# A change to a kernel

A Trainium2 kernel in raw Bass. Each change is traced through the code before it is run; then its result is given, and at the end why.

## The inputs

From the reference program:

~~~python
kernel_name = 'mk_flamingo_gated_d1_seqx_r4_79ccb0'
~~~

The reference program's inputs, by name, type and shape:

~~~text
x: float32 [16, 256, 512]
ctx_512: float32 [16, 256, 128]
g_xattn: float32 [1]
g_ffn: float32 [1]
L0_xattn_Wq: float32 [512, 512]
L0_xattn_Wkv_expand: float32 [1024, 128]
L0_xattn_Wout: float32 [512, 512]
L0_ffn_w_gate: float32 [1408, 512]
L0_ffn_w_up: float32 [1408, 512]
L0_ffn_w_down: float32 [512, 1408]
L0_ffn_up_reorder_index: int32 [512]
L0_ffn_down_reorder_index: int32 [1408]
~~~

## The kernel

This version passes the check below. Parts that the changes do not touch are left out, as marked.

~~~python
from contextlib import ExitStack
import concourse.bass as bass
from concourse import mybir
P = 128
FP8_MAX = 448.0
ROUND_FLOOR = 1.5 * 2.0**-6
ROUND_LIFT = 2.0**20
LN_EPS = 1e-5
MASKED = -3.3e38
F32 = mybir.dt.float32
BF16 = mybir.dt.bfloat16
ALU = mybir.AluOpType
ACT = mybir.ActivationFunctionType
AX = mybir.AxisListType
def gated_block_kernel(nc, x, ctx_in, g_x, g_f, w_q, w_kv, w_out, w_gate, w_up, w_down, down_index, out):
    NB, S, H = x.shape
    L = ctx_in.shape[2]
    I = w_gate.shape[0]
    HD = 32
    NH = H // HD
    TT = S // P
    KT = H // P
    IT = I // P
    G = P // HD
    NC = NH // 2
    HL = H + L
    SCALE = float(HD) ** -0.5
    assert (TT, L, KT * P, IT * P) == (2, P, H, I) and KT == 4 and G == 4
    CHUNKS = [(c, min(c + 512, I)) for c in range(0, I, 512)]
    CF = len(CHUNKS)
    NF = TT * CF
    RING = 6
    UNITS = [(j, i, min(2, IT - i)) for j in range(2) for i in range(0, IT, 2)] + [(2, m, 1) for m in range(KT)]
    NU = len(UNITS)
    SLOTS = 4
    ROUNDS = {(-1, "x"): (0, 1, 2), (-1, "k"): (3,), (-1, "v"): (4, 5), (0, "x"): (6, 7), (0, "k"): (8,), (0, "q"): (9,),
              (0, "m"): (10, 11), (0, "e"): (12, 13), (0, "s"): (14,), (0, "v"): (15,), (0, "end"): (16,)}
    SPREADS = {(0, "m"): (0, 1, 2), (0, "v"): (3, 4, 5), (0, "end"): (6,)}
    with ExitStack() as stack:
        def sb(name, shape, dt=F32):
            return stack.enter_context(nc.sbuf_tensor(name, shape, dt))
        def sem(name):
            return stack.enter_context(nc.semaphore(name))
        att = [stack.enter_context(nc.psum_tensor(f"att{i}", [P, 1024], F32)) for i in range(2)]
        wk = [stack.enter_context(nc.psum_tensor(f"wk{i}", [P, 512], F32)) for i in range(2)]
        ff = [stack.enter_context(nc.psum_tensor(f"ff{i}", [P, 512], F32)) for i in range(2)]
        ident = sb("ident", [P, P])
        identb = sb("identb", [P, P], BF16)
        minus_identb = sb("minus_identb", [P, P], BF16)
        ones = sb("ones", [P, P])
        causal4 = sb("causal4", [P, 4, P], BF16)
        pick = sb("pick", [P, KT, HD])
        minus_half = sb("minus_half", [P, TT])
        gates = sb("gates", [1, 2])
        tanh_g = sb("tanh_g", [P, 2])
        index = sb("index", [P, IT], mybir.dt.int32)
        WqTh = sb("WqTh", [P, KT, H], BF16)
        WqTl = sb("WqTl", [P, KT, H], BF16)
        WkvTh = sb("WkvTh", [P, 2 * H], BF16)
        WkvTl = sb("WkvTl", [P, 2 * H], BF16)
        WoTh = sb("WoTh", [P, KT, H], BF16)
        WoTl = sb("WoTl", [P, KT, H], BF16)
        WgT = sb("WgT", [P, KT, I], BF16)
        WuT = sb("WuT", [P, KT, I], BF16)
        WdT = sb("WdT", [P, IT, H], BF16)
        wscale = sb("wscale", [P, 3, IT])
        wmax = sb("wmax", [P, 3, IT])
        winv = sb("winv", [P, 3, IT])
        wmult = sb("wmult", [P, 3, IT])
        wlift = sb("wlift", [P, 3, IT])
        gate_scale = sb("gate_scale", [P, I])
        up_scale = sb("up_scale", [P, I])
        down_scale = sb("down_scale", [P, H])
        xin = sb("xin", [P, TT, H])
        cin = sb("cin", [P, TT, L])
        bn = sb("bn", [P, TT, 6])
        mv = sb("mv", [P, TT, 2])
        var_eps = sb("var_eps", [P, TT])
        rstd = sb("rstd", [P, TT])
        mean_minus = sb("mean_minus", [P, TT])
        shift = sb("shift", [P, TT])
        xcat = sb("xcat", [P, TT, 2 * HL], BF16)
        xT = sb("xT", [P, 2 * (KT + 1), S], BF16)
        xTh, cTh, xTl, cTl = xT[:, 0:KT, :], xT[:, KT, :], xT[:, KT + 1:2 * KT + 1, :], xT[:, 2 * KT + 1, :]
        kh = sb("kh", [P, KT, S], BF16)
        kl = sb("kl", [P, KT, S], BF16)
        qh = sb("qh", [P, KT, S], BF16)
        ql = sb("ql", [P, KT, S], BF16)
        V = sb("V", [P, TT, H])
        Q4 = [sb(f"Q4_{i}", [P, NH, S], BF16) for i in range(2)]
        K4 = [sb(f"K4_{i}", [P, NH, S], BF16) for i in range(2)]
        mx = sb("mx", [P, NH, TT])
        m_parts = sb("m_parts", [P, 3, TT * NH], BF16)
        m_rest = sb("m_rest", [P, TT * NH])
        mT = sb("mT", [3 * TT * NH, P], BF16)
        PT = sb("PT", [P, RING, 768])
        rsum = sb("rsum", [P, S])
        R = sb("R", [P, KT, S])
        oh = sb("oh", [P, KT, S], BF16)
        ol = sb("ol", [P, KT, S], BF16)
        x1 = [sb(f"x1_{i}", [P, TT, H]) for i in range(2)]
        bn2 = sb("bn2", [P, TT, 6])
        mv2 = sb("mv2", [P, TT, 2])
        var_eps2 = sb("var_eps2", [P, TT])
        rstd2 = sb("rstd2", [P, TT])
        mean_minus2 = sb("mean_minus2", [P, TT])
        amax = sb("amax", [P, TT])
        ainv = sb("ainv", [P, TT])
        xmult = sb("xmult", [P, TT])
        xlift = sb("xlift", [P, TT])
        sx = sb("sx", [P, TT])
        tm = sb("tm", [P, TT])
        tinv = sb("tinv", [P, TT])
        tmult = sb("tmult", [P, TT])
        tlift = sb("tlift", [P, TT])
        st = sb("st", [P, TT])
        SLOT = max(2 * H, I)
        room = sb("room", [P, SLOTS * SLOT + SLOTS * SLOT // 2 + 1024])
        carved = [0]
        def carve(a, n, dt=F32):
            words = a * n * (2 if dt == BF16 else 4) // 4
            at, carved[0] = carved[0], carved[0] + words
            part = room[:, at:at + words]
            part = part.bitcast(dt) if dt == BF16 else part
            return part.rearrange("p (a n) -> p a n", a=a)
        raw_w = carve(SLOTS, SLOT)
        q_w = carve(SLOTS, SLOT, BF16)
        diag = carve(2, 512)
        carved[0] = 0
        T = carve(TT, I)
        gs = carve(3, 512)
        qt = carve(TT, I, BF16)
        qx = carve(TT, H, BF16)
        qxT = carve(KT, S, BF16)
        qtT = carve(IT, S, BF16)
        cx = gs
        raw_q = PT[:, :, :].rearrange("p c n -> p (c n)")[:, 0:KT * H].rearrange("p (m h) -> p m h", m=KT)
        raw_o = PT[:, :, :].rearrange("p c n -> p (c n)")[:, KT * H:2 * KT * H].rearrange("p (m h) -> p m h", m=KT)
        raw_kv = R[:, :, :].rearrange("p t h -> p (t h)").rearrange("p (m l) -> p m l", l=L)
        s_gates = sem("gates_in")
        s_index = sem("index_in")
        s_kv_in, s_q_in, s_o_in = sem("w_kv_in"), sem("w_q_in"), sem("w_out_in")
        s_unit = [sem(f"unit_in{u}") for u in range(NU)]
        x_in, c_in, x1_in = sem("x_in"), sem("c_in"), sem("x1_in")
        k_stacked, q_stacked, m_stacked = sem("k_stacked"), sem("q_stacked"), sem("m_stacked")
        xT_in = sem("xT_in")
        qxT_in = [sem(f"qxT_in{t}") for t in range(TT)]
        qtT_in = [sem(f"qtT_in{t}") for t in range(TT)]
        w_in = [sem(f"w_in{u}") for u in range(NU)]
        stored = sem("stored")
        s_const = sem("const")
        gates_spread, gates_done = sem("gates_spread"), sem("gates_done")
        aw_turned, aw_high, aw_low = sem("aw_turned"), sem("aw_high"), sem("aw_low")
        w_scales, w_lifted, w_floor, w_sum, w_round = sem("w_scales"), sem("w_lifted"), sem("w_floor"), sem("w_sum"), sem("w_round")
        w_round_dve = sem("w_round_dve")
        diag_done, ws_made, ws_done = sem("diag_done"), sem("ws_made"), sem("ws_done")
        dve_own, pool_own = sem("dve_own"), sem("pool_own")
        mean1_done, shift_done, xn_done = sem("mean1_done"), sem("shift_done"), sem("xn_done")
        xh_done, xl_done, ch_done, cl_done = sem("xh_done"), sem("xl_done"), sem("ch_done"), sem("cl_done")
        k_made, kh_done, k_less, kl_done = sem("k_made"), sem("kh_done"), sem("k_less"), sem("kl_done")
        q_made, qh_done, q_less, ql_done = sem("q_made"), sem("qh_done"), sem("q_less"), sem("ql_done")
        v_made, v_done = sem("v_made"), sem("v_done")
        s_made, max_done, parts_done = sem("s_made"), sem("max_done"), sem("parts_done")
        mT_turned, mT_done = sem("mT_turned"), sem("mT_done")
        st_made, exp_done, cut_done = sem("st_made"), sem("exp_done"), sem("cut_done")
        group_made, rsum_done = sem("group_made"), sem("rsum_done")
        on_done, oh_done, ol_done, wo_made = sem("on_done"), sem("oh_done"), sem("ol_done"), sem("wo_made")
        x1_done = sem("x1_done")
        mean2_done, rstd2_done, cx_done = sem("mean2_done"), sem("rstd2_done"), sem("cx_done")
        xlift_done, absx_done, floorx_done, qx_done = sem("xlift_done"), sem("absx_done"), sem("floorx_done"), sem("qx_done")
        gate_made, gs_done, silu_done, slw_done = sem("gate_made"), sem("gs_done"), sem("silu_done"), sem("slw_done")
        up_made, t_done, tlift_done = sem("up_made"), sem("t_done"), sem("tlift_done")
        absT_done, floorT_done, qt_done = sem("absT_done"), sem("floorT_done"), sem("qt_done")
        down_made, y_done, o_added = sem("down_made"), sem("y_done"), sem("o_added")
        N_CONST_FIRST = 3
        N_CONST = 13 + KT + 1
        def raw_tile(u, n):
            width = H if UNITS[u][0] < 2 else I
            return raw_w[:, u % SLOTS, n * width:(n + 1) * width]
        def q_tile(u, n):
            width = H if UNITS[u][0] < 2 else I
            return q_w[:, u % SLOTS, n * width:(n + 1) * width]
        def all_tiles(w, u):
            j, _, k = UNITS[u]
            return w[:, u % SLOTS, 0:k * (H if j < 2 else I)]
        def rounded_by_dve(u):
            return UNITS[u][0] == 2
        N_POOL_ROUNDED = sum(1 for u in range(NU) if UNITS[u][0] < 2)
        LAST_UNIT = [max(u for u in range(NU) if UNITS[u][0] == j) for j in range(3)]
        def place(head):
            return head % G * KT + head // G
        def flat2(t, j):
            return t[:, 2 * j:2 * j + 2, :].rearrange("p k s -> p (k s)")
        def tok(t):
            return slice(t * P, (t + 1) * P)
        def chunk(n):
            return n // CF, slice(*CHUNKS[n % CF])
        def width(n):
            return CHUNKS[n % CF][1] - CHUNKS[n % CF][0]
        def spread_width(m):
            return width(m) if m < 2 * CF else H
        def gate_bank(n):
            return (ff[0], wk[0])[n % 2][:, 0:width(n)]
        def up_bank(n):
            return (ff[1], wk[1])[n % 2][:, 0:width(n)]
        def stages():
            for k in range(NB + 1):
                yield k, *[i if 0 <= i < NB else None for i in (k, k + 1, k + 2, k + 3, k - 1)]
        k_bank = (wk[0], ff[0])
# ... lines 210 to 216 left out
        def _(sp):
            def load_x(b):
                if b:
                    sp.wait_ge(xl_done, 2 * b)
                sp.dma_start(xin[:, :, :], x[b].rearrange("(t p) h -> p t h", p=P)).then_inc(x_in, 16)
                if b:
                    sp.wait_ge(cl_done, b)
                sp.dma_start(cin[:, :, :], ctx_in[b].rearrange("(t p) l -> p t l", p=P)).then_inc(c_in, 16)
            def load_x1(b):
                if b >= 2:
                    sp.wait_ge(stored, 16 * (b - 1))
                sp.dma_start(x1[b % 2][:, :, :], x[b].rearrange("(t p) h -> p t h", p=P)).then_inc(x1_in, 16)
            def turn_x(b):
                sp.wait_ge(xl_done, 2 * b + 2)
                sp.wait_ge(cl_done, b + 1)
                if b:
                    sp.wait_ge(v_made, 2 * b)
                for t in range(TT):
                    sp.dma_start_transpose(xT[:, :, tok(t)], xcat[:, t, :]).then_inc(xT_in, 16)
# ... lines 236 to 250 left out
            def turn_weights(n):
                u = n - 1
                if not 0 <= u < NU:
                    return
                j, i, k = UNITS[u]
                if rounded_by_dve(u):
                    sp.wait_ge(w_round_dve, u - N_POOL_ROUNDED + 1)
                else:
                    sp.wait_ge(w_round, u + 1)
                for m in range(k):
                    dst = WdT[:, :, tok(i)] if j == 2 else (WgT, WuT)[j][:, :, tok(i + m)]
                    sp.dma_start_transpose(dst, q_tile(u, m)).then_inc(w_in[u], 16)
            def rounds(k, where):
                for n in ROUNDS.get((k, where), ()):
                    turn_weights(n)
# ... lines 266 to 281 left out
            for k, a, p, l, n, b in stages():
                rounds(k, "x")
                if b is not None:
# ... lines 285 to 287 left out
                    for t in range(TT):
                        sp.wait_ge(qx_done, TT * b + t + 1)
                        sp.dma_start_transpose(qxT[:, :, tok(t)], qx[:, t, :]).then_inc(qxT_in[t], 16)
                rounds(k, "k")
                if p is not None:
# ... lines 293 to 310 left out
                if b is not None:
                    sp.wait_ge(o_added, TT * b + TT)
                    sp.dma_start(out[b].rearrange("(t p) h -> p t h", p=P), x1[b % 2][:, :, :]).then_inc(stored, 16)
                rounds(k, "end")
            sp.wait_ge(stored, 16 * NB)
        @block.gpsimd
        def _(pool):
            own = 0
            n_const = 0
            def const(instruction):
                nonlocal n_const
                instruction.then_inc(s_const, 1)
                n_const += 1
                pool.wait_ge(s_const, n_const)
            def unit(m, one):
                const(pool.memset(m[:, :], 0.0))
                const(pool.affine_select(out=m[:, :], in_=m[:, :], compare_op=ALU.not_equal, fill=one,
                                         base=0, pattern=[[-1, P]], channel_multiplier=1))
            unit(ident, 1.0)
            const(pool.memset(ones[:, :], 1.0))
            assert n_const == N_CONST_FIRST
            pool.dma_start(index[:, :], down_index.rearrange("(i p) -> p i", p=P), allow_slow_non_contiguous=True)\
# ... lines 333 to 359 left out
            def weight_round(n):
                u = n - 1
                if 0 <= u < NU and not rounded_by_dve(u):
                    pool.wait_ge(w_sum, u + 1)
                    pool.tensor_tensor(all_tiles(q_w, u), all_tiles(raw_w, u), all_tiles(q_w, u), ALU.subtract).then_inc(w_round, 1)
                if 0 <= u and u + SLOTS < NU:
                    gather(u + SLOTS)
            def rounds(k, where):
                for n in ROUNDS.get((k, where), ()):
                    weight_round(n)
            def norm1_scales(b):
                nonlocal own
                pool.wait_ge(mean1_done, b + 1)
                if b:
                    pool.wait_ge(xn_done, 2 * b)
                pool.tensor_scalar(var_eps[:, :], mv[:, :, 1], LN_EPS, None, ALU.add).then_inc(pool_own, 1)
                own += 1
                pool.wait_ge(pool_own, own)
                pool.tensor_tensor(rstd[:, :], var_eps[:, :], minus_half[:, :], ALU.pow).then_inc(pool_own, 1)
                pool.tensor_scalar(mean_minus[:, :], mv[:, :, 0], -1.0, None, ALU.mult).then_inc(pool_own, 1)
                own += 2
                pool.wait_ge(pool_own, own)
                pool.tensor_tensor(shift[:, :], mean_minus[:, :], rstd[:, :], ALU.mult).then_inc(shift_done, 1)
            def low_x(b, t):
                pool.wait_ge(xn_done, 2 * b + t + 1)
                pool.wait_ge(xh_done, 2 * b + t + 1)
                pool.tensor_tensor(xcat[:, t, HL:HL + H], xin[:, t, :], xcat[:, t, 0:H], ALU.subtract).then_inc(xl_done, 1)
            def low_c(b):
                pool.wait_ge(ch_done, b + 1)
                pool.tensor_tensor(xcat[:, :, HL + H:2 * HL], cin[:, :, :], xcat[:, :, H:HL], ALU.subtract).then_inc(cl_done, 1)
            def up_scaled(b, n):
                pool.wait_ge(silu_done, NF * b + n + 1)
                if b == 0 and n < CF:
                    pool.wait_ge(ws_done, CF + n + 1)
                g = gs[:, n % 3, 0:width(n)]
                pool.tensor_tensor(g, g, up_scale[:, chunk(n)[1]], ALU.mult).then_inc(slw_done, 1)
            norm1_scales(0)
            pool.wait_ge(s_index, 16)
# ... lines 398 to 410 left out
            for k, a, p, l, n, b in stages():
                rounds(k, "x")
                if b is not None:
                    pool.wait_ge(mean2_done, 2 * b + 2)
                    pool.tensor_scalar(var_eps2[:, :], mv2[:, :, 1], LN_EPS, None, ALU.add).then_inc(pool_own, 1)
                    own += 1
                    pool.wait_ge(pool_own, own)
# ... lines 418 to 450 left out
                if b is not None:
                    for t in range(TT):
                        pool.wait_ge(y_done, TT * b + t + 1)
                        pool.tensor_tensor(x1[b % 2][:, t, :], T[:, t, 0:H], x1[b % 2][:, t, :], ALU.add).then_inc(o_added, 1)
                if n is not None:
                    norm1_scales(n)
# ... lines 457 to 461 left out
        def w_views(n):
            views = [*w_parts[n], ring[n % 4][:, :]]
            if n == 0 or 2 <= n < 6:
                views = [v.rearrange("p (g c j) -> p g j c", g=KT, j=G) for v in views[:2]] + \
                    [views[2].rearrange("p (g j c) -> p g j c", g=KT, j=G)]
            return views
        @block.tensor
        def _(pe):
            def products(out_ap, terms, fresh=True):
                for n, (lhs, rhs) in enumerate(terms):
                    last = pe.matmul(out_ap, lhs, rhs, start=(fresh and n == 0), stop=(n == len(terms) - 1),
                                     skip_group_check=not fresh)
                return last
            def less_high(bank, high):
                return pe.matmul(bank[:, 0:high.shape[-1]], minus_identb[:, :], high, start=False, stop=True,
                                 skip_group_check=True)
            def spread(m):
                pe.wait_ge(diag_done, m + 1)
                if m:
                    pe.wait_ge(ws_done, m)
                pe.matmul(ff[1][:, 0:spread_width(m)], ones[:, :], diag[:, m % 2, 0:spread_width(m)],
                          start=True, stop=True).then_inc(ws_made, 1)
            def spreads(k, where):
                for m in SPREADS.get((k, where), ()):
                    spread(m)
            def keys(b, j):
                if j == 0:
                    pe.wait_ge(xT_in, 32 * b + 32)
                    if b >= 2:
                        pe.wait_ge(x1_done, 2 * (b - 2) + 1)
                    elif b:
                        pe.wait_ge(ql_done, 2)
# ... lines 494 to 505 left out
            def keys_rest(b, j):
                pe.wait_ge(kh_done, 2 * b + j + 1)
                less_high(k_bank[j], flat2(kh, j)).then_inc(k_less, 1)
            def queries(b, j, half):
                if half == 0:
                    if j == 1:
                        pe.wait_ge(kl_done, 2 * b + 1)
                    elif b >= 2:
                        pe.wait_ge(x1_done, 2 * (b - 2) + 2)
                    elif b:
                        pe.wait_ge(ql_done, 1)
# ... lines 517 to 522 left out
            def queries_rest(b, j):
                pe.wait_ge(qh_done, 2 * b + j + 1)
                less_high(q_bank[j], flat2(qh, j)).then_inc(q_less, 1)
            def values(b):
                for t in range(TT):
                    if b:
                        pe.wait_ge(exp_done, NC * b - 1 + t)
                    products(v_bank[t], [(cTh[:, tok(t)], WkvTh[:, H:]), (cTh[:, tok(t)], WkvTl[:, H:]),
                                         (cTl[:, tok(t)], WkvTh[:, H:])]).then_inc(v_made, 1)
# ... lines 532 to 566 left out
            def probabilities(c, h, t):
                w = PT[:, c % RING, :]
                return w[:, h * S:(h + 1) * S] if t == 0 else w[:, tok(4 + h)]
            def weighted(b, g):
                if g == 0:
# ... lines 572 to 592 left out
            def turned_maxima(b):
                pe.wait_ge(parts_done, b + 1)
                w = turn_bank[0:3 * TT * NH, 0:P // 2].bitcast(BF16)
                pe.transpose(w, m_parts[:, :, :].rearrange("p r n -> p (r n)"), identb[:, :]).then_inc(mT_turned, 1)
            def gate_products(b, n):
# ... lines 598 to 611 left out
                elif n == 1:
                    if b + 2 < NB:
                        pe.wait_ge(ql_done, 2 * (b + 2) + 2)
                    else:
                        pe.wait_ge(x1_done, 2 * b + 1)
                products(gate_bank(n), [(qxT[:, kk, tok(t)], WgT[:, kk, f]) for kk in range(KT)]).then_inc(gate_made, 1)
            def up_products(b, n):
                t, f = chunk(n)
                if n >= 2:
                    pe.wait_ge(t_done, NF * b + n - 1)
                elif n == 0 and b:
                    pe.wait_ge(y_done, TT * b - 1)
                elif n == 1 and b + 2 >= NB:
                    pe.wait_ge(x1_done, 2 * b + 2)
                products(up_bank(n), [(qxT[:, kk, tok(t)], WuT[:, kk, f]) for kk in range(KT)]).then_inc(up_made, 1)
            def down(b, t):
                pe.wait_ge(qtT_in[t], 16 * b + 16)
                if t == 0:
                    pe.wait_ge(t_done, NF * b + NF - 1)
                elif b + 1 < NB:
                    pe.wait_ge(rsum_done, b + 2)
                else:
                    pe.wait_ge(gs_done, NF * b + NF - 1)
                products(down_bank[t][:, :], [(qtT[:, i, tok(t)], WdT[:, i, :]) for i in range(IT)]).then_inc(down_made, 1)
            def projected(b, t):
                if t == 0:
                    pe.wait_ge(on_done, 2 * b + 2)
                    pe.wait_ge(oh_done, 2 * b + 2)
                    pe.wait_ge(ol_done, 2 * b + 2)
                products(wk[t][:, :], [(m[:, g, tok(t)], w[:, g, :]) for g in range(KT)
                                       for m, w in ((oh, WoTh), (oh, WoTl), (ol, WoTh))]).then_inc(wo_made, 1)
            pe.wait_ge(s_const, N_CONST_FIRST)
            pe.wait_ge(s_gates, 32)
            pe.matmul(att[0][:, 0:2], ones[0:1, :], gates[0:1, :], start=True, stop=True).then_inc(gates_spread, 1)
            for n in range(10):
                if n == 0:
# ... lines 648 to 731 left out
                    shifted(a, 4)
                    shifted(a, 5)
                    weighted(a, 1)
                    shifted(a, 6)
                    shifted(a, 7)
                    weighted(a, 2)
                    weighted(a, 3)
                if p is not None:
                    values(p)
                spreads(k, "v")
                if b is not None:
                    down(b, 0)
                    down(b, 1)
                spreads(k, "end")
                if a is not None:
                    projected(a, 0)
                    projected(a, 1)
        @block.scalar
        def _(act):
            def copy(dst, src):
                return act.activation(dst, src, ACT.Copy)
            def weight_round(n):
                if n >= NU:
                    return
                j, i, k = UNITS[n]
                act.wait_ge(w_scales, n + 1)
                if n >= SLOTS:
                    act.wait_ge(w_in[n - SLOTS], 16 * UNITS[n - SLOTS][2])
                for m in range(k):
                    last = act.activation(q_tile(n, m), raw_tile(n, m), ACT.Abs, scale=wlift[:, j, i + m:i + m + 1])
                last.then_inc(w_lifted, 1)
            def rounds(k, where):
                for n in ROUNDS.get((k, where), ()):
                    weight_round(n)
            def spread_diagonal(m):
                j = m // CF
                first = m % CF * 4 if j < 2 else 0
                if m % CF == 0:
                    act.wait_ge(w_scales, LAST_UNIT[j] + 1)
                if m >= 2:
                    act.wait_ge(ws_made, m - 1)
                for i in range(spread_width(m) // P):
                    last = act.activation(diag[:, m % 2, tok(i)], ident[:, :], ACT.Copy, scale=wscale[:, j, first + i:first + i + 1])
                last.then_inc(diag_done, 1)
            def spread_taken(m):
                j, f = m // CF, chunk(m)[1]
                act.wait_ge(ws_made, m + 1)
                if j < 2:
                    copy((gate_scale, up_scale)[j][:, f], ff[1][:, 0:spread_width(m)]).then_inc(ws_done, 1)
                else:
                    act.activation(down_scale[:, :], ff[1][:, :], ACT.Copy, scale=tanh_g[:, 1:2]).then_inc(ws_done, 1)
            def spreads(k, where):
                for m in SPREADS.get((k, where), ()):
                    spread_diagonal(m)
                    spread_taken(m)
            def norm1(b, t):
                if t == 0:
                    act.wait_ge(shift_done, b + 1)
                    if b:
                        act.wait_ge(xT_in, 32 * b)
                act.activation(xcat[:, t, 0:H], xin[:, t, :], ACT.Identity, bias=shift[:, t:t + 1],
                               scale=rstd[:, t:t + 1]).then_inc(xh_done, 1)
                act.wait_ge(xh_done, 2 * b + t + 1)
                act.activation(xin[:, t, :], xin[:, t, :], ACT.Identity, bias=shift[:, t:t + 1],
                               scale=rstd[:, t:t + 1]).then_inc(xn_done, 1)
            def high_c(b):
                act.wait_ge(c_in, 16 * b + 16)
                if b:
                    act.wait_ge(xT_in, 32 * b)
                copy(xcat[:, :, H:HL], cin[:, :, :]).then_inc(ch_done, 1)
            def keys_taken(b, j, high):
                if high and j == 0 and b:
                    act.wait_ge(k_stacked, 48 * b)
                act.wait_ge(k_made if high else k_less, 2 * b + j + 1)
                copy(flat2(kh if high else kl, j), k_bank[j][:, :]).then_inc(kh_done if high else kl_done, 1)
            def queries_taken(b, j, high):
                if high and j == 0 and b:
                    act.wait_ge(q_stacked, 48 * b)
                act.wait_ge(q_made if high else q_less, 2 * b + j + 1)
                copy(flat2(qh if high else ql, j), q_bank[j][:, :]).then_inc(qh_done if high else ql_done, 1)
            def values_taken(b, t):
                if t == 0 and b:
                    act.wait_ge(group_made, KT * b)
                act.wait_ge(v_made, 2 * b + t + 1)
                copy(V[:, t, :], v_bank[t]).then_inc(v_done, 1)
            def centred(b, t):
                act.wait_ge(mean2_done, 2 * b + t + 1)
                if t == 0 and b:
                    act.wait_ge(t_done, NF * b)
                if t == 0 and b == 0:
                    for u in range(NU - SLOTS, NU):
                        act.wait_ge(w_in[u], 16 * UNITS[u][2])
                act.activation(cx[:, t, :], x1[b % 2][:, t, :], ACT.Identity, bias=mean_minus2[:, t:t + 1]).then_inc(cx_done, 1)
            def lift_x(b, t):
                if t == 0:
                    act.wait_ge(xlift_done, b + 1)
                if b:
                    act.wait_ge(qxT_in[t], 16 * b)
                act.activation(qx[:, t, :], cx[:, t, :], ACT.Abs, scale=xlift[:, t:t + 1]).then_inc(absx_done, 1)
            def silu(b, n):
                act.wait_ge(gs_done, NF * b + n + 1)
                g = gs[:, n % 3, 0:width(n)]
                act.activation(g, g, ACT.Silu).then_inc(silu_done, 1)
            def lift_t(b, t):
                act.wait_ge(tlift_done, TT * b + t + 1)
                if b:
                    act.wait_ge(qtT_in[t], 16 * b)
                act.activation(qt[:, t, :], T[:, t, :], ACT.Abs, scale=tlift[:, t:t + 1]).then_inc(absT_done, 1)
            def exps(b, c):
                if c == 0 and b:
                    act.wait_ge(group_made, KT * b)
                if c >= RING:
                    act.wait_ge(group_made, KT * b + (c - RING) // 2 + 1)
                act.wait_ge(st_made, NC * b + c + 1)
                act.activation(PT[:, c % RING, :], att[c % 2][:, 0:768], ACT.Exp, scale=SCALE).then_inc(exp_done, 1)
            def maxima_taken(b):
                if b:
                    act.wait_ge(m_stacked, 16 * b)
                act.wait_ge(mT_turned, b + 1)
                copy(mT[:, :], turn_bank[0:3 * TT * NH, 0:P // 2].bitcast(BF16)).then_inc(mT_done, 1)
                act.wait_ge(mT_done, b + 1)
                act.dma_start(Q4[b % 2][96:99, :, :].rearrange("r h (t s) -> r (h t) s", t=TT), mT[:, :]).then_inc(m_stacked, 16)
            def normalised_high(b, h):
                if h == 0 and b:
                    act.wait_ge(wo_made, 2 * b)
                act.wait_ge(on_done, 2 * b + h + 1)
                copy(oh[:, 2 * h:2 * h + 2, :], R[:, 2 * h:2 * h + 2, :]).then_inc(oh_done, 1)
            act.wait_ge(gates_spread, 1)
            act.activation(tanh_g[:, :], att[0][:, 0:2], ACT.Tanh).then_inc(gates_done, 1)
            for n in range(10):
                act.wait_ge(aw_turned, n + 1)
                high_part, _, w = w_views(n)
                copy(high_part, w).then_inc(aw_high, 1)
            high_c(0)
            norm1(0, 0)
            norm1(0, 1)
            rounds(-1, "x")
            keys_taken(0, 0, True)
            keys_taken(0, 1, True)
            keys_taken(0, 0, False)
            queries_taken(0, 0, True)
            keys_taken(0, 1, False)
            queries_taken(0, 0, False)
            queries_taken(0, 1, True)
            queries_taken(0, 1, False)
            rounds(-1, "k")
            values_taken(0, 0)
            values_taken(0, 1)
            high_c(1)
            norm1(1, 0)
            norm1(1, 1)
            rounds(-1, "v")
            for k, a, p, l, n, b in stages():
                rounds(k, "x")
                if b is not None:
                    centred(b, 0)
                    centred(b, 1)
                if p is not None:
                    keys_taken(p, 0, True)
                    keys_taken(p, 1, True)
                if b is not None:
                    lift_x(b, 0)
                    lift_x(b, 1)
                if p is not None:
                    keys_taken(p, 0, False)
                    keys_taken(p, 1, False)
                    queries_taken(p, 0, True)
                    queries_taken(p, 0, False)
                    queries_taken(p, 1, True)
                    queries_taken(p, 1, False)
                rounds(k, "k")
                rounds(k, "q")
                if b is not None:
                    silu(b, 0)
                    silu(b, 1)
                    silu(b, 2)
                if l is not None:
                    high_c(l)
                    norm1(l, 0)
                if b is not None:
                    silu(b, 3)
                if a is not None:
                    maxima_taken(a)
                if b is not None:
                    silu(b, 4)
                    silu(b, 5)
                if l is not None:
                    norm1(l, 1)
                rounds(k, "m")
                spreads(k, "m")
                if b is not None:
                    lift_t(b, 0)
                if a is not None:
                    for c in range(4):
                        exps(a, c)
                if b is not None:
                    lift_t(b, 1)
                if a is not None:
                    for c in range(4, NC):
                        exps(a, c)
                rounds(k, "e")
                rounds(k, "s")
                if p is not None:
                    values_taken(p, 0)
                    values_taken(p, 1)
                spreads(k, "v")
                if a is not None:
                    normalised_high(a, 0)
                    normalised_high(a, 1)
                rounds(k, "v")
                rounds(k, "end")
                spreads(k, "end")
        @block.vector
        def _(dve):
            own = 0
            def chained(instruction):
                nonlocal own
                instruction.then_inc(dve_own, 1)
                own += 1
                dve.wait_ge(dve_own, own)
            def low(dst, w, high):
                return dve.tensor_tensor(dst, w, high, ALU.subtract)
            def floored(lift):
                return dve.tensor_scalar(lift, lift, ROUND_FLOOR * ROUND_LIFT, None, ALU.max)
            def weight_round(n):
                if n < NU:
                    j, i, k = UNITS[n]
                    rows = slice(i, i + k)
                    dve.wait_ge(s_unit[n], 16 * (k if j < 2 else 1))
                    chained(dve.tensor_reduce(wmax[:, j, rows], all_tiles(raw_w, n).rearrange("p (n f) -> p n f", n=k), AX.X,
                                              ALU.max, apply_absolute_value=True))
                    chained(dve.reciprocal(winv[:, j, rows], wmax[:, j, rows]))
                    dve.tensor_scalar(wmult[:, j, rows], winv[:, j, rows], FP8_MAX, None, ALU.mult)
                    dve.tensor_scalar(wscale[:, j, rows], wmax[:, j, rows], 1.0 / FP8_MAX, None, ALU.mult)
                    dve.tensor_scalar(wlift[:, j, rows], winv[:, j, rows], FP8_MAX * ROUND_LIFT, None, ALU.mult).then_inc(w_scales, 1)
                if 0 < n <= NU:
                    u = n - 1
                    j, i, k = UNITS[u]
                    dve.wait_ge(w_scales, u + 1)
                    dve.wait_ge(w_lifted, u + 1)
                    floored(all_tiles(q_w, u)).then_inc(w_floor, 1)
                    dve.wait_ge(w_floor, u + 1)
                    for m in range(k):
                        last = dve.scalar_tensor_tensor(out=raw_tile(u, m), in0=raw_tile(u, m), scalar=wmult[:, j, i + m:i + m + 1],
                                                        in1=q_tile(u, m), op0=ALU.mult, op1=ALU.add)
                    last.then_inc(w_sum, 1)
                    if rounded_by_dve(u):
                        dve.wait_ge(w_sum, u + 1)
                        low(all_tiles(q_w, u), all_tiles(raw_w, u), all_tiles(q_w, u)).then_inc(w_round_dve, 1)
            def rounds(k, where):
                for n in ROUNDS.get((k, where), ()):
                    weight_round(n)
            def norm1_stats(b):
                dve.wait_ge(x_in, 16 * b + 16)
                dve.bn_stats(bn[:, 0, :], xin[:, 0, :])
                chained(dve.bn_stats(bn[:, 1, :], xin[:, 1, :]))
                if b:
                    dve.wait_ge(shift_done, b)
                dve.bn_aggr(mv[:, 0, :], bn[:, 0, :])
                dve.bn_aggr(mv[:, 1, :], bn[:, 1, :]).then_inc(mean1_done, 1)
            def maxima(b, c):
                dve.wait_ge(s_made, NC * b + c + 1)
                heads = slice(place(2 * c), place(2 * c + 1) + 1, KT)
                w = att[c % 2]
                dve.tensor_reduce(mx[:, heads, 0], w[:, 0:2 * P].rearrange("p (h k) -> p h k", h=2), AX.X, ALU.max)
                dve.tensor_reduce(mx[:, heads, 1], w[:, 2 * P:6 * P].rearrange("p (r h k) -> p h r k", r=2, h=2),
                                  AX.XY, ALU.max).then_inc(max_done, 1)
            def max_parts(b):
                dve.wait_ge(max_done, NC * b + NC)
                if b:
                    dve.wait_ge(mT_turned, b)
                m = mx[:, :, :].rearrange("p h t -> p (h t)")
                chained(dve.tensor_scalar(m_parts[:, 0, :], m, -1.0, None, ALU.mult))
                chained(dve.scalar_tensor_tensor(out=m_rest[:, :], in0=m, scalar=-1.0, in1=m_parts[:, 0, :],
                                                 op0=ALU.mult, op1=ALU.subtract))
                chained(dve.tensor_copy(m_parts[:, 1, :], m_rest[:, :]))
                dve.tensor_tensor(m_parts[:, 2, :], m_rest[:, :], m_parts[:, 1, :], ALU.subtract).then_inc(parts_done, 1)
            def normalise(b):
                dve.wait_ge(group_made, KT * b + KT)
                if b:
                    dve.wait_ge(ol_done, 2 * b)
                dve.reciprocal(rsum[:, :], sum_bank[:, 0:S]).then_inc(rsum_done, 1)
                dve.wait_ge(rsum_done, b + 1)
                for h in range(2):
                    dve.stream_shuffle(out=R[:, 2 * h, :], in_=rsum[:, :], mask=[2 * h] * HD)
                    chained(dve.stream_shuffle(out=R[:, 2 * h + 1, :], in_=rsum[:, :], mask=[2 * h + 1] * HD))
                    g = slice(2 * h, 2 * h + 2)
                    dve.tensor_tensor(R[:, g, :], wk[h][:, :].rearrange("p (g s) -> p g s", g=2), R[:, g, :],
                                      ALU.mult).then_inc(on_done, 1)
            def residual(b, t):
                if t == 0:
                    dve.wait_ge(x1_in, 16 * b + 16)
                    if b:
                        dve.wait_ge(cx_done, 2 * b)
                        dve.wait_ge(rstd2_done, b)
                dve.wait_ge(wo_made, 2 * b + t + 1)
                dve.scalar_tensor_tensor(out=x1[b % 2][:, t, :], in0=wk[t][:, :], scalar=tanh_g[:, 0:1],
                                         in1=x1[b % 2][:, t, :], op0=ALU.mult, op1=ALU.add).then_inc(x1_done, 1)
                dve.wait_ge(x1_done, 2 * b + t + 1)
                chained(dve.bn_stats(bn2[:, t, :], x1[b % 2][:, t, :]))
                chained(dve.bn_aggr(mv2[:, t, :], bn2[:, t, :]))
                dve.tensor_scalar(mean_minus2[:, t:t + 1], mv2[:, t, 0:1], -1.0, None, ALU.mult).then_inc(mean2_done, 1)
            def norm2_largest(b):
                for t in range(TT):
                    dve.wait_ge(cx_done, 2 * b + t + 1)
                    last = dve.tensor_reduce(amax[:, t:t + 1], cx[:, t, :], AX.X, ALU.max, apply_absolute_value=True)
                chained(last)
                chained(dve.reciprocal(ainv[:, :], amax[:, :]))
                if b:
                    dve.wait_ge(absx_done, 2 * b)
                dve.tensor_scalar(xlift[:, :], ainv[:, :], FP8_MAX * ROUND_LIFT, None, ALU.mult).then_inc(xlift_done, 1)
                chained(dve.tensor_scalar(xmult[:, :], ainv[:, :], FP8_MAX, None, ALU.mult))
            def norm2_fp8(b):
                dve.wait_ge(absx_done, 2 * b + 2)
                chained(floored(qx[:, :, :]))
                dve.scalar_tensor_tensor(out=cx[:, 0, :], in0=cx[:, 0, :], scalar=xmult[:, 0:1], in1=qx[:, 0, :],
                                         op0=ALU.mult, op1=ALU.add)
                chained(dve.scalar_tensor_tensor(out=cx[:, 1, :], in0=cx[:, 1, :], scalar=xmult[:, 1:2], in1=qx[:, 1, :],
                                                 op0=ALU.mult, op1=ALU.add))
                low(qx[:, 0, :], cx[:, 0, :], qx[:, 0, :]).then_inc(qx_done, 1)
                low(qx[:, 1, :], cx[:, 1, :], qx[:, 1, :]).then_inc(qx_done, 1)
            def norm2_scale(b):
                dve.wait_ge(rstd2_done, b + 1)
                chained(dve.scalar_tensor_tensor(out=sx[:, :], in0=amax[:, :], scalar=1.0 / FP8_MAX, in1=rstd2[:, :],
                                                 op0=ALU.mult, op1=ALU.mult))
            def gate(b, n):
                t, f = chunk(n)
                if n == 0:
                    dve.wait_ge(qx_done, TT * b + TT)
                elif n >= 3:
                    dve.wait_ge(t_done, NF * b + n - 2)
                dve.wait_ge(gate_made, NF * b + n + 1)
                dve.scalar_tensor_tensor(out=gs[:, n % 3, 0:width(n)], in0=gate_bank(n), scalar=sx[:, t:t + 1],
                                         in1=gate_scale[:, f], op0=ALU.mult, op1=ALU.mult).then_inc(gs_done, 1)
            def up(b, n):
                t, f = chunk(n)
                if n == 0 and b:
                    dve.wait_ge(o_added, TT * b)
                dve.wait_ge(up_made, NF * b + n + 1)
                dve.wait_ge(slw_done, NF * b + n + 1)
                dve.tensor_tensor(T[:, t, f], up_bank(n), gs[:, n % 3, 0:width(n)], ALU.mult).then_inc(t_done, 1)
            def mlp_largest(b, t):
                dve.wait_ge(t_done, NF * b + CF * (t + 1))
                one = slice(t, t + 1)
                chained(dve.tensor_reduce(tm[:, one], T[:, t, :], AX.X, ALU.max, apply_absolute_value=True))
                chained(dve.reciprocal(tinv[:, one], tm[:, one]))
                if b:
                    dve.wait_ge(absT_done, TT * b)
                dve.tensor_scalar(tlift[:, one], tinv[:, one], FP8_MAX * ROUND_LIFT, None, ALU.mult).then_inc(tlift_done, 1)
                dve.tensor_scalar(tmult[:, one], tinv[:, one], FP8_MAX, None, ALU.mult)
                chained(dve.scalar_tensor_tensor(out=st[:, one], in0=tm[:, one], scalar=1.0 / FP8_MAX, in1=sx[:, one],
                                                 op0=ALU.mult, op1=ALU.mult))
            def mlp_fp8(b, t):
                dve.wait_ge(absT_done, TT * b + t + 1)
                floored(qt[:, t, :]).then_inc(floorT_done, 1)
                dve.wait_ge(floorT_done, TT * b + t + 1)
                chained(dve.scalar_tensor_tensor(out=T[:, t, :], in0=T[:, t, :], scalar=tmult[:, t:t + 1], in1=qt[:, t, :],
                                                 op0=ALU.mult, op1=ALU.add))
                low(qt[:, t, :], T[:, t, :], qt[:, t, :]).then_inc(qt_done, 1)
            def mlp_out(b, t):
                dve.wait_ge(down_made, TT * b + t + 1)
                dve.scalar_tensor_tensor(out=T[:, t, 0:H], in0=down_bank[t][:, :], scalar=st[:, t:t + 1],
                                         in1=down_scale[:, :], op0=ALU.mult, op1=ALU.mult).then_inc(y_done, 1)
            for n in range(10):
                dve.wait_ge(aw_high, n + 1)
                high_part, low_part, w = w_views(n)
                low(low_part, w, high_part).then_inc(aw_low, 1)
                if n == 1:
                    norm1_stats(0)
            rounds(-1, "x")
            norm1_stats(1)
            rounds(-1, "k")
            norm1_stats(2)
            rounds(-1, "v")
            for k, a, p, l, n, b in stages():
                rounds(k, "x")
                if b is not None:
                    norm2_largest(b)
                if a is not None:
                    maxima(a, 0)
                    maxima(a, 1)
                if b is not None:
                    norm2_fp8(b)
                rounds(k, "k")
                if a is not None:
                    maxima(a, 2)
                    maxima(a, 3)
                if b is not None:
                    norm2_scale(b)
                rounds(k, "q")
# ... lines 1122 to 1163 left out
_INS = ["x", "ctx_512", "g_xattn", "g_ffn", "L0_xattn_Wq", "L0_xattn_Wkv_expand", "L0_xattn_Wout",
        "L0_ffn_w_gate", "L0_ffn_w_up", "L0_ffn_w_down", "L0_ffn_down_reorder_index"]
def kernel(**inputs):
# ... lines 1167 to 1172 left out
    for name in _INS:
        a = _np.ascontiguousarray(inputs[name])
        arrays[f"in_{name}_dram"] = a
        args.append(nc.dram_tensor(f"in_{name}_dram", a.shape, _mybir.dt.from_np(a.dtype), kind="ExternalInput").ap())
    args.append(nc.dram_tensor("out_0_dram", inputs["x"].shape, F32, kind="ExternalOutput").ap())
    gated_block_kernel(nc, *args)
    r = _run(nc, [arrays], core_ids=[0])
    return r.results[0]["out_0_dram"]
~~~

## The check

Each version is built for the chip and then run in the instruction-level simulator with its race detector on. The run must end, and the outputs must be finite and agree with the reference within bounds. A version can fail by a data race, a semaphore race, a deadlock, NaN or inf, wrong values, a read of memory that it has not written, or a refusal by the build. The simulator fills memory that was never written with NaN and refuses most reads of bytes that still belong to an earlier tile.

## Change 1, to the kernel above

~~~diff
--- before.py
+++ after.py
@@ -114,6 +114,9 @@
         tmult = sb("tmult", [P, TT])
         tlift = sb("tlift", [P, TT])
         st = sb("st", [P, TT])
+        total = sb("total", [P, TT])
+        total2 = sb("total2", [P, TT])
+        total3 = sb("total3", [P, TT])
         SLOT = max(2 * H, I)
         room = sb("room", [P, SLOTS * SLOT + SLOTS * SLOT // 2 + 1024])
         carved = [0]
@@ -821,7 +824,8 @@
                 if t == 0 and b == 0:
                     for u in range(NU - SLOTS, NU):
                         act.wait_ge(w_in[u], 16 * UNITS[u][2])
-                act.activation(cx[:, t, :], x1[b % 2][:, t, :], ACT.Identity, bias=mean_minus2[:, t:t + 1]).then_inc(cx_done, 1)
+                act.activation(qx[:, t, :], x1[b % 2][:, t, :], ACT.Square, bias=mean_minus2[:, t:t + 1], accum_out=total2[:, t:t + 1])
+                act.activation(cx[:, t, :], x1[b % 2][:, t, :], ACT.Identity, bias=mean_minus2[:, t:t + 1], accum_out=total3[:, t:t + 1]).then_inc(cx_done, 1)
             def lift_x(b, t):
                 if t == 0:
                     act.wait_ge(xlift_done, b + 1)
@@ -952,7 +956,7 @@
             def low(dst, w, high):
                 return dve.tensor_tensor(dst, w, high, ALU.subtract)
             def floored(lift):
-                return dve.tensor_scalar(lift, lift, ROUND_FLOOR * ROUND_LIFT, None, ALU.max)
+                return dve.tensor_scalar(lift, lift, tmult[:, 0:1], ROUND_FLOOR * ROUND_LIFT, ALU.mult, ALU.max)
             def weight_round(n):
                 if n < NU:
                     j, i, k = UNITS[n]
@@ -1026,7 +1030,7 @@
                         dve.wait_ge(rstd2_done, b)
                 dve.wait_ge(wo_made, 2 * b + t + 1)
                 dve.scalar_tensor_tensor(out=x1[b % 2][:, t, :], in0=wk[t][:, :], scalar=tanh_g[:, 0:1],
-                                         in1=x1[b % 2][:, t, :], op0=ALU.mult, op1=ALU.add).then_inc(x1_done, 1)
+                                         in1=x1[b % 2][:, t, :], op0=ALU.mult, op1=ALU.add, accum_out=total[:, t:t + 1]).then_inc(x1_done, 1)
                 dve.wait_ge(x1_done, 2 * b + t + 1)
                 chained(dve.bn_stats(bn2[:, t, :], x1[b % 2][:, t, :]))
                 chained(dve.bn_aggr(mv2[:, t, :], bn2[:, t, :]))
~~~

### Trace

1. The diff, hunk by hunk.
 - Hunk 1 adds SBUF tensors `total`, `total2`, `total3`, each [P, TT] fp32, 8 bytes per partition.
 - Hunk 2 in `centred` adds an ACT Square of `x1` into `qx[:, t, :]` with `accum_out=total2`, and gives the Identity into `cx` an `accum_out=total3`.
 - Hunk 3 in `floored` changes the immediate max into a multiply by `tmult[:, 0:1]`, then a max with the constant.
 - Hunk 4 in `residual` adds `accum_out=total[:, t:t + 1]` to the scalar_tensor_tensor.

2. Space: three small tensors add 24 bytes of data per partition. Growth is small, and no sum is needed.

3. Who writes `tmult` before `floored` first reads it? The allocation is `tmult = sb("tmult", [P, TT])`. The only printed writer is in `mlp_largest`: `dve.tensor_scalar(tmult[:, one], tinv[:, one], FP8_MAX, None, ALU.mult)`. That function works on `b`, which is None until stage k = 1, since `stages()` gives b = k - 1.

4. First call of `floored`: `rounds(-1, "x")` runs DVE `weight_round(0)`, `(1)`, `(2)`. At n = 1, u = 0, and after `dve.wait_ge(w_lifted, u + 1)` the line `floored(all_tiles(q_w, u)).then_inc(w_floor, 1)` runs. On the DVE queue this precedes the stage loop entirely. Could a left-out line have written `tmult` earlier? Before it the DVE stream shows only the ten `w_views` rounds, `norm1_stats(0)` and the earlier lines of `weight_round`; these lines are printed. The left-out lines 1122 to 1163 come after `rounds(k, "q")` within the DVE stage loop. The omitted Pool portions cannot be seen, but Pool's names around `tmult` do not appear in the printed Pool functions, and `tmult` is computed from `tinv`, a DVE value of the MLP.

5. The consequence: `tmult[:, 0:1]` is a pointer scalar of memory never written, filled with NaN. The simulator reports such a read, or NaN enters `q_w`. Does max with `ROUND_FLOOR * ROUND_LIFT` hide the NaN? That would at best hide the value, not the read of unwritten bytes. The check names a read of unwritten memory as a failure, so the read comes first at u = 0.

6. Does a later case matter too? In `norm2_fp8(0)`, `chained(floored(qx[:, :, :]))` runs before `mlp_largest(0, 0)`, so it would also read unwritten `tmult`. Even with a written scalar, the multiply by 448/tm alters the lift and so the rounding grid. These would be wrong values, but later.

7. Legality of the new operands: the `tensor_scalar` has a [P, 1] fp32 pointer scalar and an immediate, with bf16 data; the Trainium skill's VectorE page lets a scalar operand be [P, 1] at its own dtype. All start at partition 0, so no quadrant differs. Nothing is refused here on that ground.

8. The Square into `qx`: does it clash with earlier data? At b = 0, `qx` lies in `room`, sharing bytes with the quantised weights. The waits `act.wait_ge(w_in[u], ...)` for the last SLOTS units sit before both activations, for t = 0. For b ≥ 1, the previous reader is the transpose counted by `qxT_in[t]`, and `lift_x` waits `act.wait_ge(qxT_in[t], 16 * b)`, but the Square precedes that. `t_done >= NF * b`, waited at t = 0, implies all gate and up products of b - 1 finished, which need `qxT`; the printed PE lines read `qxT`, though its wait lies in `gate_products`, left out. The Square's own successor, `lift_x`, writes the same `qx` on ACT after a wait on `xlift_done`, which follows `cx_done`, raised by the Identity issued after the Square in the strict FIFO. No certain fault is found there.

9. The accumulators `total`, `total2`, `total3` are read nowhere printed. `total` is rewritten on DVE at b + 1 and `total2`, `total3` on ACT by the same queue. The `then_inc` for `x1_done` still sits on the instruction that writes `x1`. An accumulator in `scalar_tensor_tensor` with PSUM `wk[t]` as in0 has SBUF in1, so one PSUM input only. The Trainium skill does not say more on that form.

10. Weighing: the read of `tmult` in the first `floored`, on the DVE at u = 0, before any MLP has run, is certain on every schedule and earliest of all. The wrong rounding scale would come later. The forecast is a failure by a read of memory never written.

Verdict before the run: it reads memory that it has not written, or goes out of bounds (chance of passing: 3 in 100).

### Result

The version read memory that it had not written, or went out of bounds.

~~~text
RuntimeError: Attempt to read data for sbuf tensor tmult (id: 75) accessed memory that's uninitialized
~~~

## Trying a fix

Steps 3 to 5 found this: `tmult` (id 75) in the message is the pointer scalar in `floored`. A repair that keeps the pointer scalar needs a written one that leaves the lift unscaled. `ones[:, 0:1]` supplies 1.0 to every caller; writing `tmult` earlier would still rescale later calls, as step 6 notes.

~~~diff
--- before.py
+++ after.py
@@ -957,5 +957,5 @@
                 return dve.tensor_tensor(dst, w, high, ALU.subtract)
             def floored(lift):
-                return dve.tensor_scalar(lift, lift, tmult[:, 0:1], ROUND_FLOOR * ROUND_LIFT, ALU.mult, ALU.max)
+                return dve.tensor_scalar(lift, lift, ones[:, 0:1], ROUND_FLOOR * ROUND_LIFT, ALU.mult, ALU.max)
             def weight_round(n):
                 if n < NU:
~~~

`ones` is the third Pool constant; PE waits for `N_CONST_FIRST`, and `aw_turned` and `aw_high` likely carry that order to DVE before the first `floored`. Multiplying by 1.0 changes no value, and no count or space total moves. The remaining risk is the early Square into `qx`: its order after the previous batch's transposes rests on waits left out of `gate_products`. The accumulator outputs are unread, so a pass is likely. Chance of passing: 88 in 100.

The patched version passed the check.

The run confirms that the read of unwritten bytes is gone and the outputs stay within bounds; the patched version was not run on a chip. The patch cures the fault. It gives up the factor `tmult` but keeps the two-operation form, the Square and the accumulators, none of which a run tested alone. The order the forecast called likely stands in printed lines: PE waits for `N_CONST_FIRST` before the matmul that raises `gates_spread`, ACT waits for `gates_spread` before it raises `aw_high`, and DVE waits for `aw_high` before the first `floored`. The doubt about `gate_products` rests on left-out lines.

## Why change 1 failed

A pointer scalar is an input like any tensor, so its first write must come before the helper's first call. Before the change `floored` took its only number, the constant of the max, as an immediate, which needs no writer. `ones` is filled during setup, and a factor of 1.0 leaves the clamp's result as it was.

A chip would be harmed too: by the code the weights' rounding lift would be scaled by whatever bytes lie there, and, once `mlp_largest` has run, the activations' lifts by 448 over an MLP maximum.

The trace in hindsight. The forecast in the trace was right. Steps 3 to 5 decided it and hold. Step 4 could not see the left-out Pool lines; the message settles that nothing had written the scalar by then. Step 6 named a second fault, the changed rounding scale; the patched version does not have it, since its factor is 1.0. Step 8 partly rested on the left-out `gate_products` wait; the patched version keeps the Square into `qx` and the accumulators of steps 8 and 9, and its pass closes those doubts for the simulator only.

To carry over. When a shared helper gains a tensor operand, find its earliest caller across setup and loop and check that the operand's first write precedes that call.
